# A change to a kernel

A Trainium2 kernel in Tile. Each change is traced through the code before it is run; then its result is given, and at the end why.

## The inputs

From the reference program:

~~~python
kernel_name = 'mk_gps_d1_gnn_r8_a1f707'
~~~

The reference program's inputs, by name, type and shape:

~~~text
x: float32 [1250, 512]
src: int32 [40000]
dst: int32 [40000]
edge_attr_20: float32 [40000, 20]
edge_attr_3: float32 [40000, 3]
edge_weight: float32 [40000]
L0_gnn_W_in2f_s: float32 [128, 128]
L0_gnn_W_in2f_v: float32 [128, 128]
L0_gnn_Wf1: float32 [20, 128]
L0_gnn_bf1: float32 [128]
L0_gnn_Wf2: float32 [128, 768]
L0_gnn_bf2: float32 [768]
L0_gnn_W1_s: float32 [256, 128]
L0_gnn_W1_v: float32 [256, 128]
L0_gnn_W2_s: float32 [128, 128]
L0_gnn_W2_v: float32 [128, 128]
L0_mix_Wq: float32 [512, 512]
L0_mix_bq: float32 [512]
L0_mix_Wk: float32 [512, 512]
L0_mix_bk: float32 [512]
L0_mix_Wv: float32 [512, 512]
L0_mix_bv: float32 [512]
L0_mix_Wo: float32 [512, 512]
L0_mix_bo: float32 [512]
L0_mix_gamma: float32 [512]
L0_mix_beta: float32 [512]
L0_ffn_router_w: float32 [8, 512]
L0_ffn_w_gate: float32 [8, 512, 1024]
L0_ffn_w_up: float32 [8, 512, 1024]
L0_ffn_w_down: float32 [8, 1024, 512]
~~~

## The kernel

This version passes the check below. Parts that the changes do not touch are left out, as marked.

~~~python
import math
from contextlib import ExitStack
import concourse.bass as bass
import concourse.tile as tile
from concourse import mybir
from concourse.masks import make_identity
from concourse.ap import dram_disjoint_views
from concourse._compat import with_exitstack
F32 = mybir.dt.float32
F32R = mybir.dt.float32r
BF16 = mybir.dt.bfloat16
F16 = mybir.dt.float16
I32 = mybir.dt.int32
AF = mybir.ActivationFunctionType
OP = mybir.AluOpType
AX = mybir.AxisListType
PSUM = bass.MemoryType.PSUM
DRAM = bass.MemoryType.DRAM
P = 128
N = 1250
D = 512
C = 128
E = 40000
NT = (N + P - 1) // P
NCH = (E + P - 1) // P
GC = 4
GL = 8
LE = GL * P
NG = (E + LE - 1) // LE
WN = 42
R1 = N + P
OV = 6 * P
RO = 3 * R1
RS = 39 * P
MW = 8 * 128 + 16
RBF = 20
NH = 8
NE = 8
HID = 1024
NB = 3
SB = NT
NS = NE * SB
LN_EPS = 1e-5
# ... lines 44 to 46 left out
BIG = 1.0e30
NPIECES = [(0, 512), (512, 1024), (1024, N)]
def rows(t):
    return min(P, N - t * P)
@with_exitstack
def gps_layer(ctx: ExitStack, tc: tile.TileContext, a, out):
    nc = tc.nc
    V, S, T, G = nc.vector, nc.scalar, nc.tensor, nc.gpsimd
    consts = ctx.enter_context(tc.tile_pool(name="consts", bufs=1))
    dram = ctx.enter_context(tc.tile_pool(name="dram", bufs=1, space=DRAM))
    def row_bcast(pool, name, width):
        t = pool.tile([P, width], F32, name=name + "_b")
        nc.sync.dma_start(t, bass.AP(tensor=a[name].tensor, offset=a[name].offset,
                                     ap=[[0, P], [1, width]]))
        return t
    x = consts.tile([P, NT, D], F32, name="x")
    for t in range(NT):
        nc.sync.dma_start(x[:rows(t), t, :], a["x"][t * P:t * P + rows(t), :])
    ident = consts.tile([P, P], F32, name="ident")
    make_identity(nc, ident)
    jp = consts.tile([P, P], I32, name="jp")
    G.iota(jp, pattern=[[1, P]], base=0, channel_multiplier=-1)
    lower = consts.tile([P, P], F32, name="lower")
    V.tensor_scalar(lower, jp, 0.0, None, op0=OP.is_lt)
    trash_i = consts.tile([P, 1], I32, name="trash_i")
    G.iota(trash_i, pattern=[[0, 1]], base=N, channel_multiplier=1)
    trash = consts.tile([P, 1], F32, name="trash")
    V.tensor_copy(trash, trash_i)
    place = consts.tile([P, 1], F32, name="place")
    V.tensor_scalar(place, trash, -float(N), None, op0=OP.add)
    one = consts.tile([P, 1], F32, name="one")
    V.memset(one, 1.0)
    trash1 = consts.tile([P, 1], F32, name="trash1")
    V.tensor_scalar(trash1, trash, 1.0, None, op0=OP.add)
    num_i = consts.tile([P, P], I32, name="num_i")
    G.iota(num_i, pattern=[[1, P]], base=0, channel_multiplier=0)
    num = consts.tile([P, P], F32, name="num")
    V.tensor_copy(num, num_i)
    before = consts.tile([P, P], BF16, name="before")
    V.tensor_scalar(before, jp, 0.0, None, op0=OP.is_gt)
    ones_b = consts.tile([P, P], BF16, name="ones_b")
    V.memset(ones_b, 1.0)
    first_i = consts.tile([P, NE], I32, name="first_i")
    G.iota(first_i, pattern=[[SB * P, NE]], base=0, channel_multiplier=0)
    first_slot = consts.tile([P, NE], F32, name="first_slot")
    V.tensor_copy(first_slot, first_i)
    e_i = consts.tile([P, NE], I32, name="e_i")
    G.iota(e_i, pattern=[[-1, NE]], base=NE, channel_multiplier=0)
    e_rank = consts.tile([P, NE], F32, name="e_rank")
    V.tensor_copy(e_rank, e_i)
    zd = dram.tile([N, D], F32, name="zd")
    table = dram.tile([N, D], F32, name="table")
    tab3 = dram.tile([3, N, D], BF16, name="tab3")
    sums = dram.tile([RS, MW], F32, name="sums")
    sum_views = dram_disjoint_views(sums, 3)
    f_hi = dram.tile([RBF, NCH * P], F32, name="f_hi")
    f_lo = dram.tile([RBF, NCH * P], F32, name="f_lo")
    rel_d = dram.tile([NG, LE], BF16, name="rel_d")
    to_d = dram.tile([P, NCH], F16, name="to_d")
    yb_d = dram.tile([9, NCH * P], BF16, name="yb_d")
    def rsqrt(pool, r, v, width):
        s = pool.tile([P, width], F32, name="rs_s")
        S.activation(s, v, AF.Sqrt)
        y = pool.tile([P, width], F32, name="rs_y")
        V.reciprocal(y, s)
        h = pool.tile([P, width], F32, name="rs_h")
        V.tensor_mul(h, y, y)
        V.tensor_mul(h, h, v)
        V.tensor_scalar(h, h, -0.5, 1.5, op0=OP.mult, op1=OP.add)
        V.tensor_mul(r, y, h)
    def rstd_small(pool, r, var, n):
        v = pool.tile([P, 1], F32, name="rv")
        V.tensor_scalar(v[:n], var, LN_EPS, None, op0=OP.add)
        y = pool.tile([P, 1], F32, name="ry")
        S.activation(y[:n], v[:n], AF.Ln)
        S.activation(y[:n], y[:n], AF.Exp, scale=-0.5)
        h = pool.tile([P, 1], F32, name="rh")
        V.tensor_mul(h[:n], y[:n], y[:n])
        V.tensor_mul(h[:n], h[:n], v[:n])
        V.tensor_scalar(h[:n], h[:n], -0.5, 1.5, op0=OP.mult, op1=OP.add)
        V.tensor_mul(r, y[:n], h[:n])
    def norm_stats(pool, src):
        mv = pool.tile([P, NT, 2], F32, name="mv")
        V.memset(mv, 1.0)
        for t in range(NT):
            n = rows(t)
            st = pool.tile([P, 6], F32, name="bnst", bufs=3)
            V.bn_stats(st[:n], src[:n, t, :])
            V.bn_aggr(mv[:n, t, :], st[:n])
        ve = pool.tile([P, NT], F32, name="ve")
        V.tensor_scalar(ve, mv[:, :, 1], LN_EPS, None, op0=OP.add)
        r = pool.tile([P, NT], F32, name="rstd")
        rsqrt(pool, r, ve, NT)
        return mv, r
    def normed(dst, src, mv, r, t):
        n = rows(t)
        V.tensor_scalar(dst, src, mv[:n, t, 0:1], r[:n, t:t + 1],
                        op0=OP.subtract, op1=OP.mult)
    def softplus_shifted(pool, dst, src, n, w, bias=None, scale=1.0):
        b = 0.0 if bias is None else bias
        u = pool.tile([P, w], F32, name="sp_u")
# ... lines 148 to 150 left out
        r = pool.tile([P, w], F32, name="sp_r")
        if bias is None:
            V.tensor_scalar(r[:, :n], src, scale, 0.0, op0=OP.mult, op1=OP.max)
        else:
            V.tensor_scalar(r[:, :n], src, bias, 0.0, op0=OP.add, op1=OP.max)
        return lambda: V.scalar_tensor_tensor(dst, u[:, :n], -LOG2, r[:, :n],
                                              op0=OP.add, op1=OP.add)
    ep = ExitStack()
    epool = ep.enter_context(tc.tile_pool(name="epool", bufs=1))
    ry0 = epool.tile([P, NCH], F32, name="ry0")
    yc = epool.tile([P, NCH, 3], F32, name="yc")
    to_f = epool.tile([P, NCH], F32, name="to_f")
    row_i = epool.tile([P, NCH], I32, name="row_i")
    jb_i = epool.tile([1, NG], I32, name="jb_i")
    bad_i = epool.tile([1, 1], I32, name="bad_i")
    at = ep.enter_context(tc.tile_pool(name="at", bufs=1))
    atw = ep.enter_context(tc.tile_pool(name="atw", bufs=2))
    psa = ep.enter_context(tc.tile_pool(name="psa", bufs=1, space=PSUM))
    zT = at.tile([P, 4, N], F32, name="zT")
    wq = at.tile([P, 4, D], F32, name="wq")
    kvo = at.tile([P, 4, D], F32, name="kvo")
    ksum = at.tile([P, 4, 2], F32, name="ksum")
    gamma_b = at.tile([P, D], F32, name="gamma_b")
    bias_r = at.tile([64, 4, D], F32R, name="bias_r")
    ones_r = at.tile([64, P], F32R, name="ones_r")
    def load_w(w, k):
        nc.scalar.dma_start(w[:, 0, :], a[k][0:C, :])
        nc.scalar.dma_start(w[:, 1:4, :], a[k][C:D, :].rearrange("(c i) f -> c i f", i=3))
    def proj(ps, n, t, w, b):
        T.matmul(ps[:n], ones_r[:, :n], bias_r[:, b, :], start=True, stop=False)
        for j in range(4):
            T.matmul(ps[:n], zT[:, j, t * P:t * P + n], w[:, j, :], start=False, stop=(j == 3))
    def elu1(pool, dst, ps, n):
        e = pool.tile([P, D], F32, name="elu_e")
        S.activation(e[:n], ps[:n], AF.Exp)
        V.tensor_scalar(e[:n], e[:n], 1.0, None, op0=OP.min)
        V.scalar_tensor_tensor(dst, ps[:n], 0.0, e[:n], op0=OP.max, op1=OP.add)
    with tc.tile_pool(name="p1", bufs=1) as p1, \
            tc.tile_pool(name="p1w", bufs=2) as p1w, \
            tc.tile_pool(name="ps1", bufs=3, space=PSUM) as ps1, \
            tc.tile_pool(name="ps1c", bufs=2, space=PSUM) as ps1c, \
            tc.tile_pool(name="ps1kv", bufs=1, space=PSUM) as ps1kv:
        w_in = p1.tile([P, 2, C], F32, name="w_in")
        nc.scalar.dma_start(w_in[:, 0, :], a["W_in2f_s"])
        nc.scalar.dma_start(w_in[:, 1, :], a["W_in2f_v"])
        to_i = p1.tile([P, 2, NCH], I32, name="to_i")
        nc.sync.dma_start(to_i[:, 0], a["to_pc"])
        nc.sync.dma_start(to_i[:, 1], a["to_n"])
        wk, wv, wo = (p1.tile([P, 4, D], F32, name=k) for k in ("wk", "wv", "wo"))
        zero = p1.tile([P, MW], F32, name="zero")
        V.memset(zero, 0.0)
        V.tensor_copy(to_f, to_i[:, 0])
        to_h = p1.tile([P, NCH], F16, name="to_h")
        V.tensor_copy(to_h, to_i[:, 1])
        nc.sync.dma_start(to_d, to_h)
        ZP = 3
        def zero_sums(k):
            if k * ZP < RS // P:
                nc.sync.dma_start(
                    sums[k * ZP * P:(k + 1) * ZP * P, :].rearrange("(t p) c -> p t c", p=P),
                    zero[:, None, :].to_broadcast([P, ZP, MW]))
        mv, r = norm_stats(p1w, x)
        for t in range(NT):
            n = rows(t)
            xn = p1w.tile([P, D], F32, name="xn")
            normed(xn[:n], x[:n, t, :], mv, r, t)
            ps = ps1.tile([P, 4, P], F32, name="ps")
# ... lines 218 to 222 left out
            pt = ps1.tile([P, 4, C], F32, name="ps")
# ... lines 224 to 226 left out
            tb = p1w.tile([P, D], F32, name="tb", bufs=3)
# ... lines 228 to 230 left out
            for l in range(3):
                t3 = p1w.tile([P, D], BF16, name="t3", bufs=3)
# ... lines 233 to 236 left out
        with tc.tile_pool(name="pd", bufs=1) as pd:
            wt = pd.tile([P, NCH], F32, name="wt")
            nc.sync.dma_start(wt, a["w_pc"])
            V.tensor_scalar(ry0, wt, Y0, None, op0=OP.mult)
            for k in ("r_pc", "r_n"):
                r3 = pd.tile([P, NCH, 3], F32, name="r3")
                nc.sync.dma_start(r3, a[k].rearrange("p (c i) -> p c i", i=3))
                sq = pd.tile([P, NCH, 3], F32, name="sq")
                V.tensor_mul(sq, r3, r3)
                ss = pd.tile([P, NCH], F32, name="ss")
                V.tensor_reduce(ss, sq, AX.X, OP.add)
                ir = pd.tile([P, NCH], F32, name="ir")
                rsqrt(pd, ir, ss, NCH)
                irb = ir[:, :, None].to_broadcast([P, NCH, 3])
                if k == "r_pc":
                    V.scalar_tensor_tensor(yc, r3, Y1 / Y0, irb, op0=OP.mult, op1=OP.mult)
                    continue
                yb = pd.tile([P, 3, NCH], F32, name="yb")
                V.scalar_tensor_tensor(yb.rearrange("p i c -> p c i"), r3,
                                       Y1 / Y0 / math.sqrt(3.0), irb, op0=OP.mult, op1=OP.mult)
                yb3 = pd.tile([P, 3, 3, NCH], BF16, name="yb3")
# ... lines 258 to 263 left out
            b_raw = pd.tile([64, 4, D], F32, name="b_raw")
# ... lines 265 to 270 left out
            one64 = pd.tile([64, P], F32, name="one64")
            V.memset(one64, 1.0)
            V.tensor_copy(ones_r, one64)
            fg_i = pd.tile([NG, LE], I32, name="fg_i")
            nc.sync.dma_start(fg_i, a["from_g"])
            fg = pd.tile([NG, LE], F32, name="fg")
            V.tensor_copy(fg, fg_i)
            jb = pd.tile([NG, 1], F32, name="jb")
            V.tensor_scalar(jb, fg[:, 0:1], float(N - WN), None, op0=OP.min)
            V.tensor_scalar(fg, fg, jb, None, op0=OP.subtract)
            rel = pd.tile([NG, LE], BF16, name="rel")
            V.tensor_copy(rel, fg)
            nc.sync.dma_start(rel_d, rel)
            bad = p1.tile([P, 2], F32, name="bad")
            V.memset(bad, 0.0)
            V.tensor_reduce(bad[:NG, 0:1], fg, AX.X, OP.max)
            V.tensor_reduce(bad[:NG, 1:2], fg, AX.X, OP.min)
            V.tensor_scalar(bad[:, 0:1], bad[:, 0:1], WN - 0.5, None, op0=OP.is_gt)
            V.tensor_scalar(bad[:, 1:2], bad[:, 1:2], 0.0, None, op0=OP.is_lt)
            jb_r = p1.tile([1, NG], I32, name="jb_r")
            nc.sync.dma_start(jb_r, a["from_g"][:, 0:1].rearrange("g o -> o g"))
            jb_f = p1.tile([1, NG], F32, name="jb_f")
# ... lines 293 to 300 left out
        beta_b = p1.tile([P, D], F32, name="beta_b")
        nc.scalar.dma_start(beta_b, bass.AP(tensor=a["beta"].tensor, offset=a["beta"].offset,
                                            ap=[[0, P], [1, D]]))
        with tc.tile_pool(name="pf", bufs=2) as pf:
            FP = 10
            FW = RBF * NCH // FP
            flat = [d.rearrange("k e -> (k e)").rearrange("(p w) -> p w", p=P)
                    for d in (a["fT"], f_hi[:, :], f_lo[:, :])]
            for q in range(FP):
                zero_sums(q)
                cols = slice(q * FW, (q + 1) * FW)
                fr = pf.tile([P, FW], F32, name="fr")
                nc.sync.dma_start(fr, flat[0][:, cols])
                fh = pf.tile([P, FW], F32R, name="fh")
                fl = pf.tile([P, FW], F32R, name="fl")
# ... lines 316 to 321 left out
        vts = [p1.tile([P, 4, P + 2], F32, name=f"vt{k}") for k in range(2)]
        for vt in vts:
            V.memset(vt[:, :, P:], 1.0)
        pkv = [ps1kv.tile([P, 2, P + 2], F32, name=f"pkv{k}") for k in range(2)]
        nil = p1.tile([1, 2 * (P + 2)], F32R, name="nil")
# ... lines 327 to 329 left out
        def keys_values(t):
            n = rows(t)
            pk = ps1.tile([P, D], F32, name="ps")
            proj(pk, n, t, wk, 0)
            kb = p1w.tile([P, D], F32, name="kb")
            elu1(p1w, kb[:n], pk, n)
            pv = ps1.tile([P, D], F32, name="ps")
# ... lines 337 to 339 left out
            for j in range(4):
                T.matmul(pkv[j // 2][:, j % 2, :], kb[:n, j * P:(j + 1) * P], vt[:n, j, :],
                         start=False, stop=(t == NT - 1 and j % 2 == 1))
        with tc.tile_pool(name="pt", bufs=1) as pt_, tc.tile_pool(name="ptw", bufs=2) as ptw:
            pos = pt_.tile([P, 2], F16, name="pos")
            V.memset(pos, 1.0)
            V.tensor_copy(pos[:, 1:2], place)
            cnt = pt_.tile([P, NCH, 4], F32, name="cnt")
            V.memset(cnt[:, :, 2:4], 0.0)
            pcs = {}
            def counted(k):
                for j0, j1, lo, hi in ((0, 2, 0, NCH), (2, 3, 0, NCH - 1), (3, 4, 2, NCH)):
                    u0, u1 = max(lo, k * P), min(hi, (k + 1) * P)
                    S.copy(cnt[:, u0:u1, j0:j1], pcs[k][:, u0 - k * P:u1 - k * P, j0:j1])
            QC = 20
            for q in range(0, NCH, QC):
                lo, hi = max(q - 1, 0), min(q + QC + 2, NCH)
                ids = ptw.tile([P, (QC + 3) * P], F16, name="ids")
                nc.sync.dma_start(ids[:, :(hi - lo) * P],
                                  bass.AP(tensor=to_d.tensor, offset=to_d.offset + lo * P,
                                          ap=[[0, P], [1, (hi - lo) * P]]))
                for d in range(q, min(q + QC, NCH)):
                    a0, a1 = max(d - 1, 0), min(d + 3, NCH)
                    eq = ptw.tile([P, 4, P], F16, name="eq", bufs=4)
                    V.tensor_scalar(eq[:, :a1 - a0, :].rearrange("p c e -> p (c e)"),
                                    ids[:, (a0 - lo) * P:(a1 - lo) * P],
                                    to_f[:, d:d + 1], None, op0=OP.is_equal)
                    for c, k in ((d, 0), (d - 1, 2), (d + 2, 3)):
                        if 0 <= c < NCH:
                            w = 2 if k == 0 else 1
                            if c // P not in pcs:
                                pcs[c // P] = ps1c.tile([P, P, 4], F32, name="pc")
                            T.matmul(pcs[c // P][:, c % P, k:k + w], eq[:, c - a0, :], pos[:, :w],
                                     start=True, stop=True)
                    if d % P == 1 and d > P:
                        counted(d // P - 1)
                    if d % 28 == 27 and d // 28 < NT:
                        keys_values(d // 28)
            counted(NCH // P)
            two = pt_.tile([P, NCH], F32, name="two")
            V.tensor_scalar(two, cnt[:, :, 1], -0.5, place, op0=OP.mult, op1=OP.add)
            V.tensor_scalar(two, two, 0.0, None, op0=OP.is_gt)
            near = pt_.tile([P, NCH], F32, name="near")
# ... lines 383 to 387 left out
            many = pt_.tile([P, NCH], BF16, name="many")
            V.scalar_tensor_tensor(many, cnt[:, :, 0], 2.5, near, op0=OP.is_gt, op1=OP.add)
            pm = ps1.tile([P, NCH], F32, name="ps")
            T.matmul(pm, before, many, start=True, stop=True)
            pt = ps1.tile([P, NCH], F32, name="ps")
            T.matmul(pt, ones_b, many, start=True, stop=True)
            run = [pt_.tile([P, NCH], F32, name=f"run{k}") for k in range(2)]
# ... lines 395 to 400 left out
            slot = pt_.tile([P, NCH], F32, name="slot")
            V.tensor_sub(slot, run[k], pt)
            V.tensor_add(slot, slot, pm)
            mx = pt_.tile([P, 1], F32, name="mx")
            V.tensor_scalar(mx, run[k][:, NCH - 1:], OV + 0.5, None, op0=OP.is_gt)
            bsum = pt_.tile([P, 1], F32, name="bsum")
            V.tensor_add(bsum, bad[:, 0:1], bad[:, 1:2])
            V.tensor_add(bsum, bsum, mx)
            bb = pt_.tile([P, 1], BF16, name="bb")
            V.tensor_copy(bb, bsum)
            pb = ps1.tile([P, 1], F32, name="ps")
            T.matmul(pb, ones_b, bb, start=True, stop=True)
            V.tensor_copy(bad_i, pb[0:1, :])
            own = pt_.tile([P, NCH], F32, name="own")
            own_i = pt_.tile([P, 2, NCH], I32, name="own_i")
            nc.sync.dma_start(own_i, bass.AP(tensor=a["base"].tensor, offset=a["base"].offset,
                                             ap=[[0, P], [1, 2 * NCH]]))
            base = pt_.tile([P, 2, NCH], F32, name="base")
# ... lines 419 to 423 left out
            V.tensor_scalar(fits, slot, OV - 0.5, None, op0=OP.is_lt)
            V.tensor_scalar(spare, base[:, 0], trash, None, op0=OP.add)
            V.scalar_tensor_tensor(slot, slot, float(RO), spare, op0=OP.add, op1=OP.subtract)
            V.tensor_mul(slot, slot, fits)
            V.tensor_add(slot, slot, spare)
# ... lines 429 to 431 left out
        kv = p1.tile([P, 4, P], F32, name="kv")
# ... lines 433 to 439 left out
        pkt = ps1.tile([P, 4, P], F32, name="ps")
        for j in range(4):
            T.transpose(pkt[:, j, :], kv[:, j, :], ident)
        kvt = p1.tile([P, 4, P], F32, name="kvt")
        S.copy(kvt, pkt)
        for j in range(4):
            po = ps1.tile([P, D], F32, name="ps")
# ... lines 447 to 451 left out
    with tc.tile_pool(name="p2", bufs=1) as p2, \
            tc.tile_pool(name="ps2", bufs=2, space=PSUM) as ps2:
        p2x = ExitStack()
        p2w = p2x.enter_context(tc.tile_pool(name="p2w", bufs=2))
        w1r = p2.tile([96, C], F32, name="w1r")
# ... lines 457 to 461 left out
        w1s = p2.tile([96, C], F32R, name="w1s")
        V.tensor_copy(w1s, w1r)
        V.tensor_sub(w1s[64:96], w1r[64:96], w1s[64:96].bitcast(F32))
        stack = []
        for k in range(3):
            st = p2.tile([96, LE], F32R, name=f"st{k}")
            V.memset(st.bitcast(F32), 1.0)
            stack.append(st)
        w2r = p2.tile([P, 4 * C], F32, name="w2r")
        nc.sync.dma_start(w2r, a["Wf2_o"])
        w2s = p2.tile([P, 2, 4 * C], F32R, name="w2s")
        V.tensor_copy(w2s[:, 0], w2r)
        V.tensor_sub(w2s[:, 1], w2r, w2s[:, 0].bitcast(F32))
        b2r = p2.tile([64, 4 * C], F32, name="b2r")
        V.memset(b2r, 0.0)
        for o in (0, 32):
            nc.sync.dma_start(b2r[o:o + 1, :], a["bf2_o"])
        b2s = p2.tile([64, 4 * C], F32R, name="b2s")
        V.tensor_copy(b2s, b2r)
        V.tensor_sub(b2s[32:64], b2r[32:64], b2s[32:64].bitcast(F32))
        half = p2.tile([P, 1], F32, name="half")
        V.memset(half, 0.5)
        wn_i = p2.tile([P, 1], I32, name="wn_i")
        win_no = p2.tile([P, 1], F32, name="win_no")
        nc.sync.dma_start(wn_i, a["win_no"])
        V.tensor_copy(win_no, wn_i)
        sel_f = p2.tile([9, 3, WN], F32, name="sel_f")
        sel = p2.tile([9, 3, WN], BF16, name="sel")
        nc.sync.dma_start(sel_f, a["sel"].rearrange("k (i n) -> k i n", i=3))
        V.tensor_copy(sel, sel_f)
        W3 = 3 * WN
        pyb = {}
        groups, hidden, hots, filt, took, dotp = {}, {}, {}, {}, {}, {}
        def load_group(g):
            lo = g * LE
            w = min(LE, NCH * P - lo)
            st = stack[g % 3]
            for o, d in ((0, f_hi), (32, f_lo), (64, f_hi)):
                nc.sync.dma_start(st[o:o + RBF, :w].bitcast(F32), d[:, lo:lo + w])
            rb = p2w.tile([W3, LE], BF16, name="rb", bufs=3)
            nc.sync.dma_start(rb[:, :w], bass.AP(tensor=rel_d.tensor, offset=rel_d.offset + lo,
                                                 ap=[[0, W3], [1, w]]))
            yr = p2w.tile([9, LE], BF16, name="yr", bufs=3)
            nc.sync.dma_start(yr[:, :w], yb_d[:, lo:lo + w])
            j = nc.values_load(jb_i[0:1, g:g + 1], engines=[mybir.EngineType.SP],
                               min_val=0, max_val=N - WN,
                               skip_runtime_bounds_check_because="it is clamped to that above")
            t3 = p2w.tile([W3, D], BF16, name="t3", bufs=3)
            tv = p2w.tile([W3, C], F32, name="tv", bufs=3)
            for k in range(3):
                nc.sync.dma_start(t3[k * WN:(k + 1) * WN, :], tab3[k, bass.ds(j, WN), :])
                nc.sync.dma_start(tv[k * WN:(k + 1) * WN, :],
                                  table[bass.ds(j, WN), (k + 1) * C:(k + 2) * C])
            groups[g] = (st, rb, yr, t3, tv)
        def hots_start(g):
            _, rb, _, _, _ = groups[g]
            w = min(LE, NCH * P - g * LE)
            ha = p2w.tile([W3, LE], BF16, name="ha")
            V.tensor_scalar(ha[:, :w], rb[:, :w], win_no[:W3], None, op0=OP.is_equal)
            hb = p2w.tile([W3, LE], F32, name="hb")
            hots[g] = (ha, hb)
        def half_w(hg):
            return min(GC * P, NCH * P - hg * GC * P)
        def hots_y(hg):
            g, o = hg // 2, (hg % 2) * GC * P
            w = half_w(hg)
            ha, hb = hots[g]
            yr = groups[g][2]
            py = ps2.tile([W3, GC * P], F32, name="py", bufs=1)
            T.matmul(py[:, :w], sel.rearrange("k i n -> k (i n)"), yr[:, o:o + w],
                     start=True, stop=True)
            pyb[hg] = py
        def hots_b(hg):
            g, o = hg // 2, (hg % 2) * GC * P
            w = half_w(hg)
            ha, hb = hots[g]
            V.tensor_mul(hb[:, o:o + w], ha[:, o:o + w], pyb.pop(hg)[:, :w])
        def hidden_units(hg):
            st, o = groups[hg // 2][0], (hg % 2) * GC * P
            w = half_w(hg)
            ph = ps2.tile([P, GC * P], F32, name="ph", bufs=1)
            T.matmul(ph[:, :w], w1s, st[:, o:o + w], start=True, stop=True)
            u = p2w.tile([P, GC * P], F32, name="u")
            S.activation(u[:, :w], ph[:, :w], AF.Abs)
            yield
            S.activation(u[:, :w], u[:, :w], AF.Exp, scale=-1.0)
            yield
            S.activation(u[:, :w], u[:, :w], AF.Ln, bias=half, scale=0.5)
            yield
            h = p2w.tile([P, GC * P], F32, name="h")
            V.scalar_tensor_tensor(h[:, :w], ph[:, :w], 0.0, u[:, :w], op0=OP.max, op1=OP.add)
            yield
            hs = p2w.tile([P, 2, GC * P], F32R, name="hs", bufs=3)
            S.copy(hs[:, 0, :w], h[:, :w])
            yield
            V.tensor_sub(hs[:, 1, :w], h[:, :w], hs[:, 0, :w].bitcast(F32))
            hidden[hg] = hs
        def products(c):
            hg, k = divmod(c, GC)
            g = hg // 2
            cols = slice(k * P, (k + 1) * P)
            eo = slice((c % GL) * P, (c % GL + 1) * P)
            pw = ps2.tile([P, 4, C], F32, name="pw")
            hs = hidden[hg]
            pwf = pw.rearrange("p j f -> p (j f)")
            T.matmul(pwf, ones_r, b2s, start=True, stop=False)
            for x_, y_ in ((1, 0), (0, 1), (0, 0)):
                T.matmul(pwf, hs[:, x_, cols], w2s[:, y_], start=False, stop=(x_ + y_ == 0))
            filt[c] = pw
            pg = ps2.tile([P, 4, C], F32, name="pg")
            _, _, _, t3, tv = groups[g]
            ha, hb = hots[g]
            T.matmul(pg.rearrange("p j f -> p (j f)"), ha[:, eo], t3, start=True, stop=True)
            took[c] = pg
        def dots(hg):
            g = hg // 2
            pd = ps2.tile([P, GC, C], F32, name="pd", bufs=1)
            for k in range(min(GC, NCH - hg * GC)):
                c = hg * GC + k
                eo = slice((c % GL) * P, (c % GL + 1) * P)
                T.matmul(pd[:, k, :], hots[g][1][:, eo], groups[g][4], start=True, stop=True)
            dotp[hg] = pd
        scaled = {}
        def scale(c):
            w = p2w.tile([P, 4, C], F32, name="w", bufs=3)
            S.activation(w, filt.pop(c), AF.Copy, scale=ry0[:, c:c + 1])
            scaled[c] = w
        def messages(c):
            w, pg, pd = scaled.pop(c), took.pop(c), dotp[c // GC]
            m = p2w.tile([P, 9 * C + 16], F32, name="m", bufs=4)
            mb = m[:, :9 * C].rearrange("p (j f) -> p j f", j=9)
            G.tensor_copy(m[:, 9 * C:], to_f[:, c:c + 1].to_broadcast([P, 16]))
            V.tensor_mul(mb[:, 0:2, :], pg[:, 0:1, :].to_broadcast([P, 2, C]), w[:, 0:2, :])
            V.tensor_mul(mb[:, 6:9, :], pg[:, 1:4, :], w[:, 3:4, :].to_broadcast([P, 3, C]))
            V.tensor_mul(mb[:, 2, :], pd[:, c % GC, :], w[:, 2, :])
            for i in range(3):
                if i == 0:
                    V.tensor_scalar(mb[:, 3 + i, :], mb[:, 0, :], yc[:, c, i:i + 1], None,
                                    op0=OP.mult)
                else:
                    S.activation(mb[:, 3 + i, :], mb[:, 0, :], AF.Copy, scale=yc[:, c, i:i + 1])
            G.indirect_dma_start(
                out=sum_views[c % 3][:, :],
                out_offset=bass.IndirectOffsetOnAxis(ap=row_i[:, c:c + 1], axis=0),
                in_=m[:, C:], in_offset=None, compute_op=OP.add)
        NHG = (NCH + GC - 1) // GC
        with tc.manual_schedule():
            tc.keep_in_program_order(
                S.preload_act_table_set("natural_log_exp_and_others"))
            load_group(0)
            load_group(1)
            hots_start(0)
            hots_y(0)
            for hg in range(2):
                for _ in hidden_units(hg):
                    pass
            hots_b(0)
            dots(0)
            products(0)
            scale(0)
            running = []
            for c in range(NCH):
                hg, k = divmod(c, GC)
                if c % GL == 0 and c // GL + 2 < NG:
                    load_group(c // GL + 2)
                if c + 1 < NCH:
                    if (c + 1) % GC == 0:
                        dots(hg + 1)
                    products(c + 1)
                    scale(c + 1)
                messages(c)
                if k == 0 and hg + 2 < NHG:
                    running.append(hidden_units(hg + 2))
                running = [r for r in running if next(r, r) is not r]
                if k == 2 and hg % 2 == 0 and hg // 2 + 1 < NG:
                    hots_start(hg // 2 + 1)
                if k == 0 and hg + 1 < NHG:
                    hots_y(hg + 1)
                if k == 1 and hg + 1 < NHG:
                    hots_b(hg + 1)
        p2x.close()
        pl = p2x.enter_context(tc.tile_pool(name="pl", bufs=2))
        def add_first(o, idc, k, dst):
            px = ps2.tile([P, P], F32, name="py", bufs=1)
            idb = pl.tile([P, P], F32, name="idb")
            V.tensor_copy(idb, idc.to_broadcast([P, P]))
            T.transpose(px, idb, ident)
            same = pl.tile([P, P], F32, name="same")
            V.tensor_scalar(same, px, idc, None, op0=OP.is_equal)
            scr = pl.tile([P, P], F32, name="scr")
            cn = pl.tile([P, 1], F32, name="cn")
            V.scalar_tensor_tensor(scr, px, idc, lower, op0=OP.is_equal, op1=OP.mult, accum_out=cn)
            off = pl.tile([P, 1], F32, name="off")
            V.tensor_sub(off, trash, idc)
            V.scalar_tensor_tensor(off, cn, 0.5, off, op0=OP.is_gt, op1=OP.mult)
            ri = pl.tile([P, 1], I32, name="ri")
            V.scalar_tensor_tensor(ri, off, float(k * R1), idc, op0=OP.add, op1=OP.add)
            acc = pl.tile([P, MW], F32, name="acc")
            V.memset(acc[:, 8 * C:], 0.0)
            for hf in range(2):
                pa = ps2.tile([P, 4 * C], F32, name="pw")
                T.matmul(pa, same, o[:, hf * 512:(hf + 1) * 512], start=True, stop=True)
                S.copy(acc[:, hf * 512:(hf + 1) * 512], pa)
            G.indirect_dma_start(out=dst[:, :],
                                 out_offset=bass.IndirectOffsetOnAxis(ap=ri[:, 0:1], axis=0),
                                 in_=acc, in_offset=None, compute_op=OP.add)
        with tc.manual_schedule():
            late = []
            for b in range(OV // P):
                o = pl.tile([P, MW], F32, name="o", bufs=OV // P)
                nc.sync.dma_start(o, sums[RO + b * P:RO + (b + 1) * P, :])
                late.append(o)
            for b, o in enumerate(late):
                idc = pl.tile([P, 1], F32, name="idc")
                V.tensor_scalar(idc, o[:, 8 * C:8 * C + 1], float(N - 1), None, op0=OP.min)
                add_first(o[:, :8 * C], idc, b % 3, sum_views[b % 3])
        for t in range(NT):
            n = rows(t)
            cols = slice(t * P, t * P + n)
            pq = psa.tile([P, D], F32, name="pa")
            proj(pq, n, t, wq, 2)
            q = atw.tile([P, NH, 64], F32, name="q")
            qf = q.rearrange("p h d -> p (h d)")
            elu1(atw, qf[:n], pq, n)
            qT = atw.tile([P, 4, P], F32, name="qT", bufs=1)
            def transposed():
                pt = psa.tile([P, 4, P], F32, name="pa")
                for j in range(4):
                    T.transpose(pt[:, j, :n], qf[:n, j * P:(j + 1) * P], ident[:n, :n])
                S.copy(qT[:, :, :n], pt[:, :, :n])
            transposed()
            pden = psa.tile([P, NH], F32, name="pa")
            for j in range(4):
                T.matmul(pden[:n, 2 * j:2 * j + 2], qT[:, j, :n], ksum[:, j, :],
                         start=True, stop=True)
            den = atw.tile([P, NH], F32, name="den")
            V.tensor_scalar(den[:n], pden[:n], 1e-6, None, op0=OP.max)
            V.reciprocal(den[:n], den[:n])
            V.tensor_mul(q[:n], q[:n], den[:n, :, None].to_broadcast([n, NH, 64]))
            transposed()
            po = psa.tile([P, D], F32, name="pa")
            T.matmul(po[:n], ones_r[:, :n], bias_r[:, 3, :], start=True, stop=False)
            for j in range(4):
                T.matmul(po[:n], qT[:, j, :n], kvo[:, j, :], start=False, stop=False)
            vec = po[:, C:D].rearrange("p (c i) -> p i c", i=3)
            for j in range(4):
                T.matmul(po[:n, 0:C] if j == 0 else vec[:n, j - 1, :], zT[:, j, cols], ident,
                         start=False, stop=(j == 3))
            st = atw.tile([P, 6], F32, name="st")
            mv1 = atw.tile([P, 2], F32, name="mv1")
            V.bn_stats(st[:n], po[:n])
            V.bn_aggr(mv1[:n], st[:n])
            r1 = atw.tile([P, 1], F32, name="r1")
            rstd_small(atw, r1[:n], mv1[:n, 1:2], n)
            y = atw.tile([P, D], F32, name="y", bufs=1)
# ... lines 717 to 720 left out
        with tc.If(bad_v > 0):
            zs = pl.tile([P, MW], F32, name="zs")
# ... lines 723 to 725 left out
            fr = pl.tile([RBF + 1, P], F32, name="fr_s")
            V.memset(fr, 1.0)
            one_r = pl.tile([1, P], F32, name="one_s")
            V.memset(one_r, 1.0)
            with tc.For_i(0, NCH, 1) as c:
                nc.sync.dma_start(fr[:RBF, :], a["fT"][:, bass.ds(c * P, P)])
                fi = pl.tile([P, 1], I32, name="fi_s")
                nc.sync.dma_start(fi, a["from_g"].rearrange("g e -> (g e)")[bass.ds(c * P, P)]
                                  .rearrange("(p o) -> p o", o=1))
                yk, rk, tk = (pl.tile([P, w], F32, name=f"{k}_s")
# ... lines 736 to 739 left out
                ph = ps2.tile([P, P], F32, name="ph", bufs=1)
                T.matmul(ph, w1r[:RBF + 1, :], fr, start=True, stop=True)
                u, h = (pl.tile([P, P], F32, name=f"{k}_s") for k in ("u", "h"))
                S.activation(u, ph, AF.Abs)
                S.activation(u, u, AF.Exp, scale=-1.0)
                S.activation(u, u, AF.Ln, bias=half, scale=0.5)
                V.scalar_tensor_tensor(h, ph, 0.0, u, op0=OP.max, op1=OP.add)
                pw = ps2.tile([P, 4, C], F32, name="pw")
                T.matmul(pw.rearrange("p j f -> p (j f)"), h, w2r, start=True, stop=False)
                T.matmul(pw.rearrange("p j f -> p (j f)"), one_r, b2r[0:1], start=False, stop=True)
                w = pl.tile([P, 4, C], F32, name="w_s")
                S.activation(w, pw, AF.Copy, scale=rk)
                g = pl.tile([P, 4, C], F32, name="g_s")
# ... lines 753 to 755 left out
                m = pl.tile([P, 9, C], F32, name="m_s")
                dot = pl.tile([P, C], F32, name="dot_s")
# ... lines 758 to 760 left out
                for i in (1, 2):
                    V.scalar_tensor_tensor(dot, g[:, 1 + i, :], yk[:, i:i + 1], dot,
                                           op0=OP.mult, op1=OP.add)
                V.scalar_tensor_tensor(m[:, 2, :], dot, 1.0 / math.sqrt(3.0), w[:, 2, :],
                                       op0=OP.mult, op1=OP.mult)
# ... lines 766 to 770 left out
    with tc.tile_pool(name="p3", bufs=1) as p3, \
            tc.tile_pool(name="p3w", bufs=2) as p3w, \
            tc.tile_pool(name="ps3", bufs=8, space=PSUM) as ps3:
        w1 = p3.tile([P, 2, 2, C], F32, name="w1")
        nc.sync.dma_start(w1[:, 0], a["W1_s"].rearrange("(f k) c -> f k c", k=2))
        nc.sync.dma_start(w1[:, 1], a["W1_v"].rearrange("(f k) c -> f k c", k=2))
        w2 = p3.tile([P, 2, C], F32, name="w2")
# ... lines 778 to 780 left out
        for t in range(NT):
            n = rows(t)
            ld = [p3w.tile([P, 8, C], F32, name=f"s{k}") for k in range(3)]
# ... lines 784 to 789 left out
            sT = p3w.tile([P, 8, P], F32, name="sT")
            for hf in range(2):
                pt = ps3.tile([P, 4, P], F32, name="ps")
# ... lines 793 to 795 left out
            p1t = ps3.tile([P, 4, P], F32, name="ps")
# ... lines 797 to 801 left out
            h = p3w.tile([P, 4, P], F32, name="h")
            softplus_shifted(p3w, h[:, 0, :n], p1t[:, 0, :n], n, P, scale=i1)()
            V.tensor_scalar(h[:, 1:4, :n], p1t[:, 1:4, :n], i1, None, op0=OP.mult)
            po = ps3.tile([P, 4, C], F32, name="ps")
            for q in range(4):
                T.matmul(po[:n, q, :], h[:, q, :n], w2[:, min(q, 1), :], start=True, stop=True)
            V.scalar_tensor_tensor(x[:n, t, 0:C], po[:n, 0, :], i2, x[:n, t, 0:C],
                                   op0=OP.mult, op1=OP.add)
            xv = x[:n, t, C:D].rearrange("p (c i) -> p i c", i=3)
            V.scalar_tensor_tensor(xv, po[:n, 1:4, :], i2, xv, op0=OP.mult, op1=OP.add)
    with tc.tile_pool(name="p4", bufs=1) as p4, \
            tc.tile_pool(name="p4w", bufs=2) as p4w, \
            tc.tile_pool(name="ps4", bufs=8, space=PSUM) as ps4:
        spare = p4.tile([P, D], F32, name="spare")
        V.memset(spare, 0.0)
        nc.sync.dma_start(out[N:N + P, :], spare)
        rw = p4.tile([P, 4, NE], F32, name="rw")
        nc.sync.dma_start(rw, a["rwT"].rearrange("(j p) e -> p j e", p=P))
        lg = p4.tile([P, NT, NE], F32, name="lg")
        V.memset(lg, 0.0)
        mv, r = norm_stats(p4w, x)
        for t in range(NT):
            n = rows(t)
            z = p4w.tile([P, D], F32, name="z")
# ... lines 826 to 828 left out
            pt = ps4.tile([P, 4, P], F32, name="ps")
            for j in range(4):
                T.transpose(pt[:, j, :n], z[:n, j * P:(j + 1) * P], ident[:n, :n])
            zT = p4w.tile([P, 4, P], F32, name="zT")
            S.copy(zT[:, :, :n], pt[:, :, :n])
            pl = ps4.tile([P, NE], F32, name="ps")
# ... lines 835 to 840 left out
        dmy_i = p4.tile([P, NT], I32, name="dmy_i")
        G.iota(dmy_i, pattern=[[P, NT]], base=1, channel_multiplier=1)
        tok = p4.tile([P, NT], F32, name="tok")
        V.tensor_copy(tok, dmy_i)
        valid = p4.tile([P, NT], F32, name="valid")
        V.tensor_scalar(valid, tok, float(N), None, op0=OP.is_le)
        oh = p4.tile([P, 2, NT, NE], F32, name="oh")
        def best(l, k):
            top = p4.tile([P, NT], F32, name=f"top{k}")
            V.tensor_reduce(top, l, AX.X, OP.max)
            eq = p4.tile(shape, F32, name=f"eq{k}")
            V.tensor_tensor(eq, l, top[:, :, None].to_broadcast(shape), OP.is_equal)
            V.tensor_mul(eq, eq, rank)
            first = p4.tile([P, NT], F32, name=f"first{k}")
            V.tensor_reduce(first, eq, AX.X, OP.max)
            V.tensor_tensor(oh[:, k], rank, first[:, :, None].to_broadcast(shape), OP.is_equal)
            return top
        top1 = best(lg, 0)
        lg2 = p4.tile(shape, F32, name="lg2")
        V.scalar_tensor_tensor(lg2, oh[:, 0], -BIG, lg, op0=OP.mult, op1=OP.add)
        top2 = best(lg2, 1)
        gate = p4.tile([P, 2, NT], F32, name="gate")
        V.tensor_sub(gate[:, 1], top2, top1)
        S.activation(gate[:, 1], gate[:, 1], AF.Exp)
        V.tensor_scalar(gate[:, 0], gate[:, 1], 1.0, None, op0=OP.add)
        V.reciprocal(gate[:, 0], gate[:, 0])
        V.tensor_mul(gate[:, 1], gate[:, 1], gate[:, 0])
        V.tensor_mul(gate, gate, valid[:, None, :].to_broadcast([P, 2, NT]))
        V.tensor_mul(oh, oh, valid[:, None, :, None].to_broadcast([P, 2, NT, NE]))
        mb = p4.tile([P, NT + 1, NE], BF16, name="mb")
        V.memset(mb, 0.0)
        V.tensor_add(mb[:, :NT], oh[:, 0], oh[:, 1])
        pos = ps4.tile([P, NT + 1, NE], F32, name="ps")
        T.matmul(pos, before, mb, start=True, stop=False)
# ... lines 875 to 878 left out
        slots = p4.tile(shape, F32, name="slots")
        V.tensor_add(slots, pos[:, :NT], first_slot[:, None, :].to_broadcast(shape))
        cnt = p4.tile([1, NE], F32, name="cnt")
        V.tensor_copy(cnt, pos[0:1, NT, :])
        V.tensor_mul(oh, oh, slots[:, None].to_broadcast([P, 2, NT, NE]))
        slot = p4.tile([P, 2, NT], F32, name="slot")
        V.tensor_reduce(slot, oh, AX.X, OP.add)
        si = p4.tile([P, 2, NT], I32, name="si")
        V.tensor_copy(si, slot)
        ri = p4.tile([P, 2, NT], I32, name="ri")
        V.tensor_scalar(ri, si, P - 1, None, op0=OP.bitwise_and)
        V.tensor_scalar(si, si, 7, None, op0=OP.arith_shift_right)
        row = p4.tile([P, 2, NT], F32, name="row")
        blk = p4.tile([P, 2, NT], F32, name="blk")
        V.tensor_copy(row, ri)
        V.tensor_copy(blk, si)
        idv = p4.tile([P, NT], F32, name="idv")
        V.tensor_mul(idv, tok, valid)
        with tc.tile_pool(name="p4t", bufs=1) as p4t:
            at_row = p4t.tile([P, 2 * NT, P], F32, name="at_row")
            at_blk = p4t.tile([P, 2, NT, NS], F32, name="at_blk")
            id_blk = p4t.tile([P, 2 * NT, NS], F32, name="id_blk")
# ... lines 901 to 912 left out
            pid = ps4.tile([P, NS], F32, name="ps")
            for i in range(2 * NT):
                T.matmul(pid, at_row[:, i, :], id_blk[:, i, :], start=(i == 0), stop=(i == 2 * NT - 1))
            pwt = ps4.tile([P, NS], F32, name="ps")
# ... lines 917 to 919 left out
        wts = p4.tile([P, NS], F32, name="wts")
        V.tensor_copy(wts, pwt)
        ids = p4.tile([P, NS], F32, name="ids")
        V.tensor_copy(ids, pid)
        idg = p4.tile([P, NS], I32, name="idg")
        V.tensor_scalar(idg, ids, -1.0, 0.0, op0=OP.add, op1=OP.max)
        off = p4.tile([P, NS], F32, name="off")
        V.tensor_scalar(off, ids, 0.0, trash1, op0=OP.is_equal, op1=OP.mult)
        ida = p4.tile([P, NS], I32, name="ida")
        V.scalar_tensor_tensor(ida, ids, -1.0, off, op0=OP.add, op1=OP.add)
        def gather_rows(dst, idx):
            G.indirect_dma_start(out=dst, out_offset=None, in_=zd[:, :],
                                 in_offset=bass.IndirectOffsetOnAxis(ap=idx, axis=0))
        def add_rows(src, idx):
            G.indirect_dma_start(out=out, out_offset=bass.IndirectOffsetOnAxis(ap=idx, axis=0),
                                 in_=src, in_offset=None, compute_op=OP.add)
        with tc.tile_pool(name="p5w", bufs=10) as p5w, \
                tc.tile_pool(name="p5r", bufs=3) as p5r, \
                tc.tile_pool(name="p5", bufs=1) as p5, \
                tc.tile_pool(name="p5x", bufs=2) as p5x:
            def piece(src):
                raw = p5r.tile([P, src.shape[1] * src.shape[2]], F32, name="raw")
                nc.sync.dma_start(raw.rearrange("p (j f) -> p j f", j=src.shape[1]), src)
                hl = p5w.tile([P, 2, raw.shape[1]], F32R, name="hl")
                S.copy(hl[:, 0], raw)
                V.tensor_sub(hl[:, 1], raw, hl[:, 0].bitcast(F32))
                return hl.rearrange("p h (j f) -> p h j f", j=src.shape[1])
            PASSES = ((1, 0), (0, 1), (0, 0))
            CAP = NB * P
            for e in range(NE):
                xT = p5x.tile([P, 2, 4, CAP], F32R, name="xT")
                for b in range(NB):
                    s = e * SB + b
                    xg = p4w.tile([P, D], F32, name="xg", bufs=4)
                    gather_rows(xg, idg[:, s:s + 1])
                    pt = ps4.tile([P, 4, P], F32, name="ps")
# ... lines 956 to 960 left out
                act = p5.tile([P, 2, 8, CAP], F32R, name="act")
                for c in range(4):
# ... lines 963 to 965 left out
                    for h in range(2):
                        q = 2 * c + h
                        hs = slice(h * P, (h + 1) * P)
                        pg, pu = (ps4.tile([P, 512], F32, name="ps") for _ in range(2))
# ... lines 970 to 976 left out
                        sl = p4w.tile([P, CAP], F32, name="sl")
# ... lines 978 to 983 left out
                for b in range(NB):
                    s = e * SB + b
                    cols = slice(b * P, (b + 1) * P)
                    py = ps4.tile([P, D], F32, name="ps")
                    n = 0
                    for q in range(8):
                        for kw, kx in PASSES:
                            T.matmul(py, act[:, kx, q, cols], down[q // 2][:, kw, q % 2, :],
                                     start=(n == 0), stop=(n == 23))
                            n += 1
                    y = p4w.tile([P, D], F32, name="y", bufs=3)
                    S.activation(y, py, AF.Copy, scale=wts[:, s:s + 1])
                    add_rows(y, ida[:, s:s + 1])
        nbf = p4.tile([1, NE], F32, name="nbf")
        nbi = p4.tile([1, NE + 1], I32, name="nbi")
        V.tensor_scalar(nbf, cnt, float(P - 1), None, op0=OP.add)
        V.tensor_copy(nbi[:, :NE], nbf)
        V.tensor_scalar(nbi[:, :NE], nbi[:, :NE], 7, None, op0=OP.arith_shift_right)
        V.tensor_copy(nbf, nbi[:, :NE])
        mx = p4.tile([1, 1], F32, name="mx")
        V.tensor_reduce(mx, nbf, AX.X, OP.max)
        V.tensor_copy(nbi[:, NE:], mx)
        most = nc.values_load(nbi[0:1, NE:NE + 1], min_val=0, max_val=SB)
        with tc.If(most > NB), tc.tile_pool(name="p6", bufs=1) as p6:
            for e in range(NE):
                nb = nc.values_load(nbi[0:1, e:e + 1], min_val=0, max_val=SB)
                with tc.For_i(NB, nb, 1) as b:
                    wg, wu = (p6.tile([P, 4, HID], F32, name=k) for k in ("wg", "wu"))
                    wd = p6.tile([P, 8, D], F32, name="wd")
                    for w, k in ((wg, "w_gate"), (wu, "w_up"), (wd, "w_down")):
                        nc.sync.dma_start(w, a[k][e].rearrange("(j p) f -> p j f", p=P))
                    gi, ai = (p6.tile([P, 1], I32, name=k) for k in ("gi", "ai"))
                    wt = p6.tile([P, 1], F32, name="wt1")
                    for d, s in ((gi, idg), (ai, ida), (wt, wts)):
                        V.tensor_copy(d, s[:, bass.ds(b + e * SB, 1)])
                    xg = p6.tile([P, D], F32, name="xg")
                    gather_rows(xg, gi[:, 0:1])
                    pt = ps4.tile([P, 4, P], F32, name="ps")
                    for j in range(4):
                        T.transpose(pt[:, j, :], xg[:, j * P:(j + 1) * P], ident)
                    xT = p6.tile([P, 4, P], F32, name="xT")
                    S.copy(xT, pt)
                    act = p6.tile([P, 8, P], F32, name="act")
                    for q in range(8):
                        hs = slice(q * P, (q + 1) * P)
                        pg, pu = (ps4.tile([P, P], F32, name="ps") for _ in range(2))
# ... lines 1030 to 1034 left out
                    py = ps4.tile([P, D], F32, name="ps")
                    for q in range(8):
                        T.matmul(py, act[:, q, :], wd[:, q, :], start=(q == 0), stop=(q == 7))
                    y = p6.tile([P, D], F32, name="y")
                    V.tensor_scalar(y, py, wt, None, op0=OP.mult)
                    add_rows(y, ai[:, 0:1])
def kernel(**inputs):
# ... lines 1042 to 1045 left out
    def by_chunk(v, fill):
        v = v.reshape(E, -1)
        padded = np.full((NCH * P, v.shape[1]), fill, v.dtype)
        padded[:E] = v
        return np.ascontiguousarray(
            padded.reshape(NCH, P, v.shape[1]).transpose(1, 0, 2)).reshape(P, -1)
    def in_order(v, n, fill):
        v = v.reshape(E, -1)
        padded = np.full((n, v.shape[1]), fill, v.dtype)
        padded[:E] = v
        return padded
# ... lines 1057 to 1059 left out
    arrays = {
        "x": i["x"],
        "from_g": np.pad(dst, (0, NG * LE - E), mode="edge").reshape(NG, LE),
        "to_pc": to.reshape(NCH, P).T,
        "to_n": to.reshape(P, NCH),
# ... lines 1065 to 1069 left out
        "win_no": np.resize(group % WN, P).astype(np.int32).reshape(P, 1),
        "sel": (group[None, :] // WN == np.arange(9)[:, None] % 3).astype(np.float32),
        "Wf1": i["L0_gnn_Wf1"],
        "bf1": i["L0_gnn_bf1"].reshape(1, C),
# ... lines 1074 to 1087 left out
    a = {k[3:]: nc.dram_tensor(k, v.shape, mybir.dt.from_np(v.dtype), kind="ExternalInput").ap()
         for k, v in arrays.items()}
    out = nc.dram_tensor("out", (N + P, D), F32, kind="ExternalOutput").ap()
# ... lines 1091 to 1095 left out
~~~

## The check

Each version is built for the chip and then run in the instruction-level simulator with its race detector on. The run must end, and the outputs must be finite and agree with the reference within bounds. A version can fail by a data race, a semaphore race, a deadlock, NaN or inf, wrong values, a read of memory that it has not written, or a refusal by the build. The simulator fills memory that was never written with NaN and refuses most reads of bytes that still belong to an earlier tile. Tile gives a tile its slot at its first write; tiles of one tag take their slots in the order in which the code first writes them, while other ready work may be reordered; a deadlock over slots is found when the kernel is built.

## Change 1, to the kernel above

~~~diff
--- before.py
+++ after.py
@@ -527,15 +527,15 @@
             w = half_w(hg)
             ha, hb = hots[g]
             yr = groups[g][2]
-            py = ps2.tile([W3, GC * P], F32, name="py", bufs=1)
-            T.matmul(py[:, :w], sel.rearrange("k i n -> k (i n)"), yr[:, o:o + w],
+            py = ps2.tile([P, GC * P], F32, name="ph", bufs=1)
+            T.matmul(py[:W3, :w], sel.rearrange("k i n -> k (i n)"), yr[:, o:o + w],
                      start=True, stop=True)
             pyb[hg] = py
         def hots_b(hg):
             g, o = hg // 2, (hg % 2) * GC * P
             w = half_w(hg)
             ha, hb = hots[g]
-            V.tensor_mul(hb[:, o:o + w], ha[:, o:o + w], pyb.pop(hg)[:, :w])
+            V.tensor_mul(hb[:, o:o + w], ha[:, o:o + w], pyb.pop(hg)[:W3, :w])
         def hidden_units(hg):
             st, o = groups[hg // 2][0], (hg % 2) * GC * P
             w = half_w(hg)
@@ -543,13 +543,14 @@
             T.matmul(ph[:, :w], w1s, st[:, o:o + w], start=True, stop=True)
             u = p2w.tile([P, GC * P], F32, name="u")
             S.activation(u[:, :w], ph[:, :w], AF.Abs)
+            h = p2w.tile([P, GC * P], F32, name="h")
+            V.tensor_scalar(h[:, :w], ph[:, :w], 0.0, None, op0=OP.max)
             yield
             S.activation(u[:, :w], u[:, :w], AF.Exp, scale=-1.0)
             yield
             S.activation(u[:, :w], u[:, :w], AF.Ln, bias=half, scale=0.5)
             yield
-            h = p2w.tile([P, GC * P], F32, name="h")
-            V.scalar_tensor_tensor(h[:, :w], ph[:, :w], 0.0, u[:, :w], op0=OP.max, op1=OP.add)
+            G.tensor_add(h[:, :w], h[:, :w], u[:, :w])
             yield
             hs = p2w.tile([P, 2, GC * P], F32R, name="hs", bufs=3)
             S.copy(hs[:, 0, :w], h[:, :w])
@@ -575,7 +576,7 @@
             took[c] = pg
         def dots(hg):
             g = hg // 2
-            pd = ps2.tile([P, GC, C], F32, name="pd", bufs=1)
+            pd = ps2.tile([P, GC, C], F32, name="pd")
             for k in range(min(GC, NCH - hg * GC)):
                 c = hg * GC + k
                 eo = slice((c % GL) * P, (c % GL + 1) * P)
@@ -633,16 +634,16 @@
                 if k == 0 and hg + 2 < NHG:
                     running.append(hidden_units(hg + 2))
                 running = [r for r in running if next(r, r) is not r]
-                if k == 2 and hg % 2 == 0 and hg // 2 + 1 < NG:
+                if k == 0 and hg % 2 == 1 and hg // 2 + 1 < NG:
                     hots_start(hg // 2 + 1)
-                if k == 0 and hg + 1 < NHG:
+                if k == 1 and hg + 1 < NHG:
                     hots_y(hg + 1)
-                if k == 1 and hg + 1 < NHG:
+                if k == 2 and hg + 1 < NHG:
                     hots_b(hg + 1)
         p2x.close()
         pl = p2x.enter_context(tc.tile_pool(name="pl", bufs=2))
         def add_first(o, idc, k, dst):
-            px = ps2.tile([P, P], F32, name="py", bufs=1)
+            px = ps2.tile([P, P], F32, name="ph", bufs=1)
             idb = pl.tile([P, P], F32, name="idb")
             V.tensor_copy(idb, idc.to_broadcast([P, P]))
             T.transpose(px, idb, ident)
~~~

### Trace

1. The hunks in the diff's order.
 a. `hots_y`: `py` becomes `[P, GC * P]` under tag `ph` with `bufs=1`. The matmul writes `py[:W3, :w]`, with W3 = 126.
 b. `hots_b`: it reads `[:W3, :w]` of that tile.
 c. `hidden_units`: `h` is first written right after Abs by `V.tensor_scalar(... op0=OP.max)` from PSUM. The later two-input Vector operation becomes `G.tensor_add(h, h, u)`.
 d. `dots`: `pd` loses `bufs=1` and takes the pool's 2.
 e. Main loop: `hots_start` moves to k == 0 of odd hg, `hots_y` to k == 1, `hots_b` to k == 2.
 f. `add_first`: `px` moves from tag `py` to tag `ph`.

2. PSUM space. Before: psa 1, ph 1, py 1, pw 2, pg 2, pd 1, which is 8 banks. After: psa 1, ph 1, pw 2, pg 2, pd 2, again 8. A `[P, 512]` F32 tile is 2048 bytes per partition, exactly one bank. The space fits.

3. Operands. Does `G.tensor_add` touch PSUM? `h` and `u` are both `p2w` tiles in SBUF, so the Trainium skill's rule that GpSimd cannot access PSUM is kept. `V.tensor_scalar` has the single PSUM input `ph`, which is legal. All operands start at partition 0. The arithmetic is the same: max(ph, 0) + u. `h[:, :w]` is written before it is read, over the same w. Nothing wrong in value here.

4. The generator's steps. Before: Abs, Exp, Ln, h, copy, subtract, separated by five yields. After: Abs with max, Exp, Ln, add, copy, subtract, also five yields. `hidden[hg]` is therefore set on the same trip. A generator begun at (hg, k=0) for hg+2 sets `hidden[hg+2]` at (hg+1, k=1). Its first use is `products` at (hg+1, k=3). In order.

5. Slots of `h`, two of them. A new `h` is written at k=0 of each hg. The previous generator's `h` is last read at k=1 of that same hg. The one before that was finished a whole half-group earlier. Two slots suffice.

6. Main-loop order for the hots. First trips: hg=0 has `hots_y(1)` at c=1 and `hots_b(1)` at c=2, with `hots[0]` made in the prologue; `dots(1)` comes at c=3. At hg=1, c=4, `hots_start(1)` runs; at c=5 `hots_y(2)`; at c=6 `hots_b(2)`; at c=7 `dots(2)` and `products(8)`. Every reader follows its writer.
 A middle trip, hg=41: `hots_start(21)` at k=0, then `hots_y(42)`, `hots_b(42)`, and `dots(42)` at k=3.
 Last: NCH = 313, NHG = 79, NG = 40. At hg=77, `hots_start(39)` satisfies 39 < 40, and half-group 78 with w = 128 follows the same way. No key is missing.

7. Slots of `ha` and `hb`, two each. At hg = 2g+1, k=0, `hots_start(g+1)` needs the slot of group g-1. The last readers of group g-1 are `products` and `dots` for its final chunk and half, issued before group g's chunks were taken. That is released work.

8. The two-slot `pd`. `dots(hg+1)` is issued at k=3 before `messages(c)` of that same chunk, which still reads `dotp[hg]`. With two slots the new one is free, since `pd` of hg-1 had its last read in half-group hg-1. This loosens an earlier wait.

9. The shared `ph` slot in the main loop. At k=0 `hidden_units(hg+2)` writes ph, and Abs and max both read it in the same step. At k=1 `hots_y(hg+1)` takes the slot after those reads. At k=2 `hots_b(hg+1)` reads it. At the next k=0 a new ph may be written. Each tile's readers precede the next tile's writer in program order, so the loop alternates cleanly.

10. The shared slot in the prologue, whose lines the diff leaves as they were:
 `hots_start(0)`, `hots_y(0)`, `for hg in range(2): for _ in hidden_units(hg): pass`, `hots_b(0)`.
 The only slot of tag `ph` goes first to `py` of half-group 0, at the matmul in `hots_y(0)`. Its reader is `V.tensor_mul(hb..., pyb.pop(hg)[:W3, :w])` in `hots_b(0)`, written after both `hidden_units` runs. Does something between need the slot? Yes: `T.matmul(ph[:, :w], w1s, ...)` of `hidden_units(0)` is the first write of a second tile of that tag, and must wait for the release of `py`.

11. Can `hots_b(0)` run ahead of it? The block is `with tc.manual_schedule():`, which by its name and by the loop's hand-placed interleaving keeps each engine's written order. On the Vector queue, `V.tensor_scalar(h[:, :w], ph[:, :w], 0.0, ...)` of `hidden_units(0)` stands before the `tensor_mul` of `hots_b(0)`. The Trainium skill says VectorE's queue is strict FIFO.
 So the chain closes: the ph matmul waits for the py slot; the slot waits for the `tensor_mul`; the `tensor_mul` stands behind the `tensor_scalar`; and that waits for the ph matmul. In the earlier version `py` had its own bank, so this order was harmless there.

12. Could the cycle be avoided by reordering? Under ordinary scheduling the `tensor_mul` depends only on `ha` and `py` and would be ready work. The printed code, however, puts it inside the manual block. That block's exact treatment is the one uncertainty.

13. The remaining places. In `add_first`, `px` under tag `ph` is written by the transpose and read by two Vector operations in the same call. The next block's `px` is written after those reads, so that use closes. The later `ph` in the `tc.If` loop has its readers right after it. The partly elided functions (kernel, keys_values, norm_stats, softplus_shifted) take no part in this tag.

14. Weighing. Values, shapes, bank count and main-loop order hold. The prologue holds the single `ph` slot across two `hidden_units` runs that need it, with its release behind them on Vector. The forecast is a deadlock over that slot, met when the kernel is built; a pass would need `hots_b(0)` to be moved ahead despite the manual schedule.

Verdict before the run: it deadlocks (chance of passing: 8 in 100).

### Result

The version deadlocked.

~~~text
DeadlockException: Deadlock detected!
Tile ph_2735 (needed by I-2736, InstMatmult from kernel.py::543) is waiting for a slot of tag 'ph' (without tag= or offset=, a tile's tag is its name) of pool 'ps2' (bufs=1); all of that tag's slots are held by ph_2733.
If the tiles on a line above must be live at the same time, raise bufs= for their tag or give some of them another tag.
  line 1092, in kernel: with tile.TileContext(nc) as tc:
~~~

## Trying a fix

Steps 10 and 11 found this fault. The message's ph_2733 is `py` of half-group 0, and ph_2735, needed by the matmul I-2736 at line 543, is `ph` of `hidden_units(0)`. The repair must place the reader in `hots_b(0)` before `hidden_units(0)`, since another bank would exceed the eight.

~~~diff
--- before.py
+++ after.py
@@ -614,8 +614,8 @@
             hots_start(0)
             hots_y(0)
+            hots_b(0)
             for hg in range(2):
                 for _ in hidden_units(hg):
                     pass
-            hots_b(0)
             dots(0)
             products(0)
~~~

`hots_b(0)` needs only `ha` and `py`, both ready after `hots_y(0)`, so it releases the slot before each `hidden_units` matmul. In the loop, the `ph` readers at k == 0 precede `hots_y` at k == 1, and `hots_b` at k == 2 precedes the next `ph`. Banks stay at eight and the values are unchanged. The remaining risk is a second wait among the reordered Vector and GpSimd work, or a left-out line; none shows in the printed order. Chance of passing: 91 in 100.

The patched version passed the check.

The patched version passed, though it was not run on a chip. The patch cures the fault, keeps all of the change, and gives up starting `hidden_units(0)` before `hots_b(0)` has read `py`. The cause's "must place the reader in `hots_b(0)` before `hidden_units(0)`" is too strong: `hots_y(0)` could instead have moved behind the loop. The run tested the change's hunks together and proves none of them alone. No other printed place needs mending.

## Why change 1 failed

The deciding rule is the message's: a tile waits while all slots of its tag are held. The manual block adds the other half, since Vector's written order stands and the release stays behind work that needs the next tile. Before the change, `py` had its own tag and bank, so the same prologue order closed no cycle. The message names only the waiting matmul and the holder; the Vector half is read from the code.

On a chip. The build stops while the instructions are being ordered, so no program exists and nothing reaches a chip.

The trace in hindsight. The forecast was right. Steps 10 and 11 decided it, and both hold.

Recounted: eight banks in step 2, five yields in step 4, and NCH = 313, NHG = 79, NG = 40 with a last width of 128 in step 6. All agree with the code. One side remark in step 13 is false: `norm_stats` is printed whole, not partly elided; nothing rests on it.

Step 12 left open how the manual block treats ready work. The result shows that `hots_b(0)` was not moved ahead of the waiting matmul. The patched version passed, which agrees with steps 2 to 9 and with the slot uses in step 13, for the check. No deciding step rested on left-out lines, and no second fault showed.

To carry over. When two tiles are merged onto one single-slot tag inside a manual schedule, walk the prologue as well as the loop: no tile's last reader may stand, in its engine's written order, behind work that needs the next tile's first write. A reader merely written later can be harmless: the passing kernel's `dots(hg + 1)` stands before `messages(c)`, which still reads the single-slot `pd`.
